# A change to a kernel

A Trainium2 kernel in raw Bass. Each change is traced through the code before it is run; then its result is given, and at the end why.

## The inputs

From the reference program:

~~~python
kernel_name = 'mk_flamingo_gated_d1_seqx_r4_4a05f3'
~~~

The reference program's inputs, by name, type and shape:

~~~text
x: float32 [16, 100, 256]
ctx_1024: float32 [16, 361, 256]
g_xattn: float32 [1]
g_ffn: float32 [1]
L0_xattn_Wq: float32 [256, 256]
L0_xattn_bq: float32 [256]
L0_xattn_Wk: float32 [256, 256]
L0_xattn_bk: float32 [256]
L0_xattn_Wv: float32 [256, 256]
L0_xattn_bv: float32 [256]
L0_xattn_Wh: float32 [256, 256]
L0_xattn_bh: float32 [256]
L0_ffn_norm_w: float32 [256]
L0_ffn_w1: float32 [1024, 256]
L0_ffn_w3: float32 [1024, 256]
L0_ffn_w2: float32 [256, 1024]
L0_ffn_gate_w: float32 [8, 256]
L0_ffn_a1: float32 [8, 16, 256]
L0_ffn_b1: float32 [8, 1024, 16]
L0_ffn_a3: float32 [8, 16, 256]
L0_ffn_b3: float32 [8, 1024, 16]
L0_ffn_a2: float32 [8, 16, 1024]
L0_ffn_b2: float32 [8, 256, 16]
~~~

## The kernel

This version passes the check below. Parts that the changes do not touch are left out, as marked.

~~~python
from contextlib import ExitStack
import concourse.bass as bass
from concourse import mybir
ALU = mybir.AluOpType
ACT = mybir.ActivationFunctionType
F32 = mybir.dt.float32
F32R = mybir.dt.float32r
U32 = mybir.dt.uint32
I32 = mybir.dt.int32
AX = mybir.AxisListType
B, S, D = 16, 100, 256
T, TP = 361, 362
H, DH = 16, 16
KT = D // 128
NQ = 4
T0 = [0, 121, 241]
TW = [121, 120, 120]
NT = len(T0)
UN = NQ * NT
VW = DH + 1
CS = 4 * S
NC = B // 4
E_, R, F = 8, 16, 1024
FT = F // 128
ER = E_ * R
LN_EPS, RMS_EPS = 1e-5, 1e-6
def spread(ap, axis, n):
    return ap.broadcast_to([n if i == axis else w for i, w in enumerate(ap.shape)])
def program(nc, x, ctxT, g_x, g_f, wqT, bq, wkT, bk, wvT, bv, whT, bh,
            norm_w, w1T, w3T, w2T, agT, b1T, b3T, a2T, b2T, out):
    es = ExitStack()
    with es:
        sb = lambda n, s, d=F32: es.enter_context(nc.sbuf_tensor(n, s, d))
        sem = lambda n: es.enter_context(nc.semaphore(n))
# ... lines 35 to 37 left out
        xs = sb("xs", [S, B, D])
        ident = sb("ident", [128, 128])
# ... lines 40 to 43 left out
        nmr = sb("nmr", [S, B])
        gx = sb("gx", [128, 1])
        tgx = sb("tgx", [128, 1])
        nw = sb("nw", [128, KT])
# ... lines 48 to 51 left out
        nms = sb("nms", [S, B])
        rt = sb("rt", [S, B])
        gi = sb("gi", [S, B], I32)
        erow_i = sb("erow_i", [128, 1], I32)
        erow_s = sb("erow_s", [128, 1], I32)
        erow = sb("erow", [128, 1])
        lg = sb("lg", [S, 4, E_])
        top = sb("top", [S, 4, 8])
# ... lines 60 to 66 stand in the diff
            wq = sb0("wq", [128, KT, D])
            xn = sb0("xn", [S, 8, D])
            xnT = sb0("xnT", [128, KT, B * S])
            qn = sb0("qn", [128, 2, 2, 4, KT, S], F32R)
# ... lines 71 to 78 stand in the diff
        wst = sba("wst", [128, 2, KT, D])
        wkv = sba("wkv", [128, 2, 2, KT, D], F32R)
        craw = sba("craw", [128, 2, KT, TP])
# ... lines 82 to 100 left out
        on = sba("on", [S, H, DH])
        xr = sba("xr", [S, D])
        ot = sba("ot", [128, KT, S])
# ... lines 104 to 110 stand in the diff
        uTh = sb("uTh", [ER, 2, CS], F32R)
        uTl = sb("uTl", [ER, 2, CS], F32R)
        wbT[0] = sb("wbT0", [128, 2, CS])
        sil = sb("sil", [128, 2, CS])
        uth[0] = sb("uth0", [ER, 4, CS], F32R)
        utl[0] = sb("utl0", [ER, 4, CS], F32R)
        mk[0] = sb("mk0", [ER, 2, CS])
        md = sb("md", [ER, CS])
        hb = sb("hb", [128, 2, CS])
        awh = sb("awh", [128, 2, 2, CS], F32R)
        awl = sb("awl", [128, 2, 2, CS], F32R)
# ... lines 122 to 124 left out
        tth[1] = sb("tth1", [128, KT, CS], F32R)
        ttl[1] = sb("ttl1", [128, KT, CS], F32R)
        with ExitStack() as half:
            zt = half.enter_context(nc.sbuf_tensor("zt", [ER, 2, CS], F32))
        fo = sb("fo", [128, 2, CS])
        zm = sb("zm", [ER, CS])
        mk[1] = sb("mk1", [ER, 2, CS])
        wbT[1] = sb("wbT1", [128, 2, CS])
        uth[1] = sb("uth1", [ER, 4, CS], F32R)
        utl[1] = sb("utl1", [ER, 4, CS], F32R)
        ps = [es.enter_context(nc.psum_tensor(f"bank{i}", [128, 512], F32)) for i in range(8)]
        pS, pT, pO, pP = ps[0:2], ps[2:5], ps[5], ps[6:8]
        pY, pU, pZ = ps[0:2], ps[2:4], ps[4:6]
        later = NC - 1
# ... lines 139 to 152 stand in the diff
                       (a2[:, fs], a2h[:, fs], a2l[:, fs]), (w2[:, fs], w2h[:, fs], w2l[:, fs])]
# ... lines 154 to 161 stand in the diff
        kst = [[sem(f"s_kst{i}_{g}") for g in range(4)] for i in range(3)]
        klst = [[sem(f"s_klst{i}_{g}") for g in range(4)] for i in range(3)]
        q_first = sem("s_q_first")
# ... lines 165 to 168 left out
        x_in = [sem(f"s_x_in{i}") for i in range(NC)]
# ... lines 170 to 175 left out
        def wait(eng, name, value):
            s = m[name] if isinstance(name, str) else name
            if isinstance(value, int) and value <= 0:
                return
            eng.wait_ge(s, value)
# ... lines 181 to 188 left out
        def _(sp):
            def x_load(c):
                sp.dma_start(xs[:, 4 * c:4 * c + 4, :], x[4 * c:4 * c + 4].rearrange("b s d -> s b d")).then_inc(x_in[c], 16)
            sp.dma_start(xs[:, 0:2, :], x[0:2].rearrange("b s d -> s b d")).then_inc(x_in[0], 16)
# ... lines 193 to 206 left out
            def body(i):
                if i == -2:
# ... lines 209 to 222 left out
                    sp.wait_ge(m["q_l"], 2 * KT)
                    for hl in range(2):
                        sp.dma_start(q_dram[hl, :, 0, KT * S:], qn[:, 0, hl, 1:].rearrange("p b j s -> p (b j s)").bitcast(F32)).then_inc(q_out[0], 16)
                if i == -1:
                    sp.wait_ge(m["q_l"], 3 * KT)
                    for hl in range(2):
                        sp.dma_start(q_dram[hl, :, 1, :], qn[:, 1, hl].rearrange("p b j s -> p (b j s)").bitcast(F32)).then_inc(q_out[1], 16)
                    sp.wait_ge(m["act_kh"], KT * 2)
# ... lines 231 to 234 left out
                    sp.dma_start(v_dram.rearrange("(h s) d -> h s d", h=H), spread(bv.rearrange("(h o d) -> h o d", h=H, o=1), 1, S)).then_inc(m["w_in"], 16)
                    sp.dma_start(wh[:], whT).then_inc(m["w_in"], 16)
                if has_o(i):
                    wait(sp, "dve_on", i)
                    sp.dma_start(o_dram[i - 1].rearrange("(h s) d -> s h d", h=H), on[:]).then_inc(m["xo"], 16)
                if has_k(i) and i >= 0:
                    wait(sp, "pe_st", i * UN)
                    sp.wait_ge(m["pe_s"], i * H + H)
                    sp.wait_ge(m["act_kh"], KT * (i + 3))
# ... lines 244 to 247 left out
                if i == 0:
                    sp.wait_ge(m["w_in"], 2 * 16)
                    sp.dma_start(xr[:], v_dram.rearrange("(r c) d -> r (c d)", c=H)).then_inc(m["xi"], 16)
                if has_o(i):
                    wait(sp, "xo", 16 * i)
                    wait(sp, "pe_onT", i)
# ... lines 254 to 263 stand in the diff
            pool.wait_ge(m["ident_ok"], 1)
            nc.gpsimd.affine_select(out=ident[:], in_=ident[:], compare_op=ALU.not_equal, fill=1.0, base=0,
                                    pattern=[[-1, 128]], channel_multiplier=1).then_inc(m["ident_ok"], 1)
            nc.gpsimd.iota(erow_i[:], pattern=[[0, 1]], base=0, channel_multiplier=1).then_inc(m["iota_ok"], 1)
            for n in range(3):
                nc.gpsimd.memset(QS[n][:].bitcast(F32), 0.0).then_inc(m["zero"], 1)
            def low_w(w):
                pool.wait_ge(m["wkv_h"], w + 1)
                nc.gpsimd.tensor_tensor(wkv[:, w, 1], wst[:, w], wkv[:, w, 0].bitcast(F32), ALU.subtract).then_inc(m["wkv_l"], 1)
            def ctx_low(b):
# ... lines 274 to 277 left out
                nc.gpsimd.tensor_tensor(cth[:, b % 2, 1], craw[:, b % 2], cth[:, b % 2, 0].bitcast(F32), ALU.subtract).then_inc(m["ctx_l"], 1)
# ... lines 279 to 340 left out
            def w_low(p):
                whole_w, high, low = pieces[p]
                pool.wait_ge(m["a_w"], p + 1)
                nc.gpsimd.tensor_tensor(low, whole_w, high.bitcast(F32), ALU.subtract).then_inc(m["p_w"], 1)
            def second(n):
                pool.wait_ge(m["d_mk"], 2 * n + 2)
                nc.gpsimd.tensor_tensor(md[:], mk[n % 2][:, 1], mk[n % 2][:, 0], ALU.subtract).then_inc(m["p_md"], 1)
            def second_u(n, low):
                pool.wait_ge(m["p_md"], n + 1)
                if low:
                    pool.wait_ge(m["d_ul"], 2 * n + 2)
                else:
                    pool.wait_ge(m["a_uh"], 2 * n + 2)
                nc.gpsimd.tensor_tensor((uth, utl)[low][n % 2][:, 2:4], (uTh, uTl)[low][:].bitcast(F32),
                                        spread(md[:].rearrange("p (o s) -> p o s", o=1), 1, 2), ALU.mult).then_inc(m["p_u1"], 1)
            def slot_low(g, slot):
                pool.wait_ge(m["a_awh"], 2 * g + slot + 1)
                nc.gpsimd.tensor_tensor(awl[:, g % 2, slot], hb[:, slot], awh[:, g % 2, slot].bitcast(F32), ALU.subtract).then_inc(m["p_awl"], 1)
            def sum_low(g):
                pool.wait_ge(m["a_sh"], g + 1)
                nc.gpsimd.tensor_tensor(awsl[:, g % 2], aws[:], awsh[:, g % 2].bitcast(F32), ALU.subtract).then_inc(m["p_sl"], 1)
# ... lines 362 to 373 left out
            w_low(5)
            w_low(6)
            for g in range(NC * FT):
                c, f = g // FT, g % FT
# ... lines 378 to 389 stand in the diff
                    if f == 6:
                        second_u(c + 1, 1)
        @block.scalar
        def _(act):
            act.dma_start(xs[:, 2:4, :], x[2:4].rearrange("b s d -> s b d")).then_inc(x_half, 16)
# ... lines 395 to 399 left out
            def high_w(w):
                wait(act, ("wk_in", "wv_in")[w], (32, 16)[w])
                nc.scalar.activation(wkv[:, w, 0], wst[:, w], ACT.Copy).then_inc(m["wkv_h"], 1)
            def ctx_high():
                act.wait_ge(ctx_in[1], 16)
                act.wait_ge(m["craw_ok"], 1)
                nc.scalar.activation(cth[:, 1, 0], craw[:, 1], ACT.Copy).then_inc(m["ctx_ha"], 1)
            def turned(n):
                act.wait_ge(m["xnT_t"], n + 1)
                nc.scalar.activation(xnT[:, :, 2 * n * S:2 * (n + 1) * S].rearrange("p k (b s) -> p b k s", b=2),
                                     (pT[2], pO)[n % 2][:, 0:2 * KT * S].rearrange("p (b k s) -> p b k s", b=2, k=KT),
                                     ACT.Copy).then_inc(m["xnT_ok"], 1)
# ... lines 412 to 498 left out
            def w_high(p):
                whole_w, high, low = pieces[p]
                if p == 0:
                    act.wait_ge(m["fw_in"], 11 * 16)
                    act.wait_ge(m["pe_v"], NT * B)
                    act.wait_ge(m["pe_st"], (B - 2) * UN)
                nc.scalar.activation(high, whole_w, ACT.Copy).then_inc(m["a_w"], 1)
            def normed_x(n, k):
                b = 4 * n + k
                act.wait_ge(m["nw"], 13 if n < 2 else 26)
                wait(act, "pe_t1", 2 * n)
                nc.scalar.activation(tx[:, k], xs[:, b, :], ACT.Identity, bias=nms[:, b:b + 1], scale=scl[:, b:b + 1]).then_inc(m["a_tx"], 1)
            def tokens_high(n, j):
                act.wait_ge(m["pe_t1"], 2 * n + j + 1)
                if n == 0:
                    act.wait_ge(m["pe_st"], (B - 2) * UN)
                bank = pX[n][j]
# ... lines 516 to 529 stand in the diff
                wait(act, "d_hb", n - 1)
                nc.scalar.activation(sil[:, slot], pU[0][:, 0:CS], ACT.Silu).then_inc(m["a_sil"], 1)
            def slot_high(g, slot):
                act.wait_ge(m["d_aw"], 2 * g + slot + 1)
                wait(act, "pe_z", g - 1)
                nc.scalar.activation(awh[:, g % 2, slot], hb[:, slot], ACT.Copy).then_inc(m["a_awh"], 1)
            def sum_high(g):
                act.wait_ge(m["d_aws"], g + 1)
                wait(act, "pe_fy", g - 1)
                nc.scalar.activation(awsh[:, g % 2], aws[:], ACT.Copy).then_inc(m["a_sh"], 1)
            def out_half(c):
                act.wait_ge(m["pe_b2"], 2 * c + 1)
                nc.scalar.activation(fo[:, 0], pY[0][:, 0:CS], ACT.Copy).then_inc(m["a_fo"], 1)
            def body(i):
# ... lines 544 to 549 left out
                if has_o(i):
                    wait(act, "pe_pv", i * UN)
                    wait(act, "pe_oT", i - 1)
                    nc.scalar.activation(osb[:].rearrange("p q s -> p (q s)"), pO[:, 0:CS], ACT.Copy).then_inc(m["act_o"], 1)
# ... lines 554 to 593 left out
                if i == 0:
# ... lines 595 to 597 left out
                    nc.scalar.activation(tgf[:], gf[:], ACT.Tanh).then_inc(m["tgf_ok"], 1)
                if i == 1:
                    q_store(3)
                if i == B - 3:
                    for k in range(4):
                        normed_x(0, k)
                if i == B - 2:
# ... lines 605 to 639 stand in the diff
            nc.vector.memset(va[:, :, :, :, DH:VW], 1.0).then_inc(m["va_ok"], 1)
            nc.vector.memset(craw[:, :, :, T:TP], 0.0).then_inc(m["craw_ok"], 1)
# ... lines 642 to 649 left out
            def stat(c):
                dve.wait_ge(x_in[c], 16)
                for b in range(4 * c, 4 * c + 4):
                    if b == 2:
                        dve.wait_ge(x_half, 16)
                    nc.vector.bn_stats(stats[:, b, :], xs[:, b, :]).then_inc(m["st0"], 1)
            def spread_of(n, b0, b1):
# ... lines 657 to 660 left out
                nc.vector.tensor_scalar(rv[:, b0:b1], mv[:, b0:b1, 1], LN_EPS, None, ALU.add).then_inc(m["st2"], 1)
                dve.wait_ge(m["st2"], n + 1)
                nc.vector.reciprocal(rv[:, b0:b1], rv[:, b0:b1]).then_inc(m["st3"], 1)
            def shift_of(n, b0, b1):
                dve.wait_ge(m["rstd_ok"], n + 1)
                nc.vector.scalar_tensor_tensor(nmr[:, b0:b1], mv[:, b0:b1, 0], -1.0, rstd[:, b0:b1], ALU.mult, ALU.mult).then_inc(m["nmr_ok"], 1)
# ... lines 667 to 683 left out
            def variance(b):
                dve.wait_ge(m["dve_x1"], b + 1)
                nc.vector.bn_stats(stats[:, b, :], xs[:, b, :]).then_inc(m["g0"], 1)
                dve.wait_ge(m["g0"], b + 1)
                nc.vector.bn_aggr(mv[:, b, :], stats[:, b, :]).then_inc(m["g1"], 1)
            def root(group, k):
                r = slice(group * (B // 2), (group + 1) * (B // 2))
                if k:
                    wait(dve, "nw", 13 * group + k)
                else:
                    wait(dve, "g1", (group + 1) * (B // 2))
# ... lines 695 to 706 left out
                else:
                    last = nc.vector.scalar_tensor_tensor(scl[:, r], rt[:, r], 1.5, scl[:, r], ALU.add, ALU.mult)
                last.then_inc(m["nw"], 1)
            def tokens_low(n, j):
                dve.wait_ge(m["a_tth"], 2 * n + j + 1)
                bank = pX[n][j]
                nc.vector.scalar_tensor_tensor(ttl[n % 2][:, j], bank[:, 0:CS], nw[:, j:j + 1], tth[n % 2][:, j].bitcast(F32),
# ... lines 714 to 720 stand in the diff
                wait(dve, "pe_w", n)
                for k in range(4):
                    nc.vector.max(top[:, k], lg[:, k]).then_inc(m["d_max"], 1)
                for k in range(4):
                    dve.wait_ge(m["d_max"], 4 * n + k + 1)
                    nc.vector.max_index(topi[:, k], top[:, k], lg[:, k]).then_inc(m["d_idx"], 1)
# ... lines 727 to 736 stand in the diff
            def masks(n):
                dve.wait_ge(m["pe_ix"], n + 1)
                for slot in range(2):
                    nc.vector.tensor_scalar(mk[n % 2][:, slot], bI[n][slot][:, 0:CS], erow[:, 0:1], 2.0,
                                            ALU.is_equal, ALU.mult).then_inc(m["d_mk"], 1)
            def first_u(n, low):
                dve.wait_ge(m["d_mk"], 2 * n + 2)
                dve.wait_ge(m["d_ul"], 2 * n + 2)
                nc.vector.tensor_tensor((uth, utl)[low][n % 2][:, 0:2], (uTh, uTl)[low][:].bitcast(F32),
                                        spread(mk[n % 2][:, 0:1], 1, 2), ALU.mult).then_inc(m["d_u0"], 1)
            def gated(g, slot):
                n = 2 * g + slot
                dve.wait_ge(m["a_sil"], n + 1)
                dve.wait_ge(m["pe_h3"], n + 1)
                wait(dve, "a_awh", n - 1)
                wait(dve, "p_awl", n - 1)
                nc.vector.tensor_tensor(hb[:, slot], sil[:, slot], pU[1][:, 0:CS], ALU.mult).then_inc(m["d_hb"], 1)
            def weighted(g, slot):
# ... lines 755 to 767 stand in the diff
                for slot in range(2):
                    nc.vector.tensor_tensor(zt[:, slot], pZ[slot][:, 0:CS], mk[c % 2][:, slot], ALU.mult).then_inc(m["d_zt"], 1)
                dve.wait_ge(m["d_zt"], 2 * c + 2)
                wait(dve, "pe_b2", 2 * c)
                nc.vector.tensor_tensor(zm[:], zt[:, 0], zt[:, 1], ALU.add).then_inc(m["d_zm"], 1)
            def out_half(c):
                dve.wait_ge(m["pe_b2"], 2 * c + 2)
                nc.vector.tensor_copy(fo[:, 1], pY[1][:, 0:CS]).then_inc(m["d_fo"], 1)
            def added(c, pair):
                dve.wait_ge(m["pe_out"], 2 * c + pair + 1)
                xb = xs[:, 4 * c + 2 * pair:4 * c + 2 * pair + 2, :].rearrange("p b d -> p (b d)")
                nc.vector.scalar_tensor_tensor(xb, ps[6 + pair][0:S, 0:2 * D], tgf[0:S, :], xb, ALU.mult, ALU.add).then_inc(m["f_out"], 1)
# ... lines 780 to 783 left out
            def quotient(i):
# ... lines 785 to 787 left out
                nc.vector.tensor_tensor(on[:], o3[:, :, 0:DH], spread(rz[:].rearrange("p (h o) -> p h o", o=1), 2, DH),
                                        ALU.mult).then_inc(m["dve_on"], 1)
# ... lines 790 to 792 left out
            def first_sum(i):
                dve.wait_ge(m["pe_y"], i)
                wait(dve, "xb_ok", i - 1)
                nc.vector.scalar_tensor_tensor(xs[:, i - 2, :], pP[1][0:S, 0:D], tgx[0:S, :], xs[:, i - 2, :],
                                               ALU.mult, ALU.add).then_inc(m["dve_x1"], 1)
# ... lines 798 to 805 left out
            nc.vector.tensor_scalar(erow_s[:], erow_i[:], 4, None, ALU.logical_shift_right).then_inc(m["erow_s"], 1)
            dve.wait_ge(m["erow_s"], 1)
            nc.vector.tensor_copy(erow[:], erow_s[:]).then_inc(m["erow_ok"], 1)
# ... lines 809 to 855 left out
            def body(i):
# ... lines 857 to 896 left out
                if has_y(i):
                    turned_o(i)
# ... lines 899 to 907 stand in the diff
                if i == 1:
                    dve.wait_ge(m["pe_y"], 1)
                    dve.wait_ge(m["tg_ok"], 1)
                    nc.vector.tensor_tensor(bhs[:], pP[1][0:S, 0:D], bhs[:], ALU.add).then_inc(m["bh_ok"], 1)
                    dve.wait_ge(m["bh_ok"], 1)
                    nc.vector.tensor_scalar(tbh[:], bhs[:], tgx[0:S, :], None, ALU.mult).then_inc(m["tbh_ok"], 1)
# ... lines 914 to 926 left out
            dve.wait_ge(m["tgf_ok"], 1)
            for g in range(NC * FT):
                c, f = g // FT, g % FT
                more = c + 1 < NC
                gated(g, 0)
                if g == 0:
                    shares(B)
# ... lines 934 to 942 stand in the diff
                    for k in range(5):
                        if 5 * (f - 4) + k < 13:
# ... lines 945 to 951 stand in the diff
                    low_rank(c - 1)
# ... lines 953 to 962 stand in the diff
                    variance(15)
                if more and f == 2:
                    tokens_low(c + 1, 0)
                    tokens_low(c + 1, 1)
                if more and f == 3:
                    logits(c + 1)
                    best_two(c + 1)
                if more and f == 4:
# ... lines 971 to 982 stand in the diff
        @block.tensor
        def _(pe):
            mm = nc.tensor.matmul
# ... lines 986 to 1063 left out
            def pv_unit(b, u):
                n = b * UN + u
                q, t = u // NT, u % NT
                if u == 0:
                    wait(pe, "act_o", b)
                    pe.wait_ge(m["act_v"], NT * (b + 1))
                pe.wait_ge(m["act_e"], n + 1)
                for g in range(4):
                    last = mm(pO[32 * g:32 * g + VW, q * S:(q + 1) * S], va[0:TW[t], b % 3, t, 4 * q + g, :],
                              pt[0:TW[t], u, g * S:(g + 1) * S], start=t == 0, stop=t == NT - 1)
                last.then_inc(m["pe_pv"], 1)
# ... lines 1075 to 1084 left out
            def on_turn(i):
# ... lines 1086 to 1092 left out
                for j in range(KT):
                    last = nc.tensor.transpose(pP[1][:, j * S:(j + 1) * S],
                                               xr[:, j * 128:(j + 1) * 128], ident[0:S, 0:S])
                last.then_inc(m["pe_onT"], 1)
            def y_proj(i):
                wait(pe, "dve_ot", i)
                if i == 1:
                    pe.wait_ge(m["w_in"], 2 * 16)
# ... lines 1101 to 1107 stand in the diff
                    if j == 0:
                        pe.wait_ge(m["act_c"], 2 * (B - 1))
                    else:
                        pe.wait_ge(m["d_ttl"], 1)
# ... lines 1112 to 1115 left out
                pe.wait_ge(m["a_tx"], 4 * n + 4)
                for k in range(4):
                    last = nc.tensor.transpose(bank[:, k * S:(k + 1) * S], tx[:, k, j * 128:(j + 1) * 128], ident[0:S, 0:S])
                last.then_inc(m["pe_t1"], 1)
            def gate(n):
                if n == 0:
                    pe.wait_ge(m["p_w"], 1)
# ... lines 1123 to 1132 stand in the diff
                    if a and n:
                        pe.wait_ge(m["d_lg"], n + 1)
                    elif a:
                        pe.wait_ge(m["act_c"], 2 * B)
                    for t, (hw, hc) in enumerate(TERMS):
# ... lines 1138 to 1140 left out
                    last.then_inc(m["pe_u"], 1)
            def index_turn(n):
                pe.wait_ge(m["d_ul"], 2 * n + 2)
                pe.wait_ge(m["d_ix"], n + 1)
                for slot in range(2):
                    for k in range(4):
                        last = nc.tensor.transpose(bI[n][slot][:, k * S:(k + 1) * S], spread(pk[:, slot, k:k + 1], 1, 128), ident[0:S, 0:S])
# ... lines 1148 to 1157 stand in the diff
                fs = slice(f * 128, (f + 1) * 128)
                if g == 0:
# ... lines 1160 to 1166 stand in the diff
                    wait(pe, "d_hb", 2 * g)
                for t, (hw, hc) in enumerate(TERMS):
                    for j in range(KT):
                        mm(pU[a][:, 0:CS], up_w[a][hw][:, j, fs], tt[hc][c % 2][:, j, :], start=t + j == 0, stop=False)
                if f == 0 and a == 0:
                    pe.wait_ge(m["d_u0"], 2 * c + 2)
                for t, (hw, hc) in enumerate(TERMS):
                    last = mm(pU[a][:, 0:CS], up_b[a][hw][:, fs], ut[hc][c % 2][:, a, :], start=False, stop=t == 2)
                last.then_inc(m[("pe_h1", "pe_h3")[a]], 1)
            def delta(g, a):
                c, f = g // FT, g % FT
                fs = slice(f * 128, (f + 1) * 128)
                if a == 0:
                    pe.wait_ge(m["a_sil"], 2 * g + 1)
                else:
                    pe.wait_ge(m["d_hb"], 2 * g + 1)
                if f == 0 and a == 0:
                    pe.wait_ge(m["p_u1"], 2 * c + 2)
                for t, (hw, hc) in enumerate(TERMS):
                    last = mm(pU[a][:, 0:CS], up_b[a][hw][:, fs], ut[hc][c % 2][:, 2 + a, :], start=False, stop=t == 2, skip_group_check=True)
                last.then_inc(m[("pe_h1", "pe_h3")[a]], 1)
            def low(g):
                c, f = g // FT, g % FT
                if g == 0:
                    pe.wait_ge(m["act_o"], B)
                    pe.wait_ge(m["p_w"], 6)
# ... lines 1193 to 1199 stand in the diff
                        mm(pZ[slot][:, 0:CS], w[:, f, :], awh[:, g % 2, slot], start=f + hw == 0, stop=False)
                pe.wait_ge(m["p_awl"], 2 * g + 2)
                for slot in range(2):
                    last = mm(pZ[slot][:, 0:CS], a2h[:, f, :], awl[:, g % 2, slot], start=False, stop=f == FT - 1)
                last.then_inc(m["pe_z"], 1)
            def down(g, half):
                c, f = g // FT, g % FT
                ds = slice(half * 128, (half + 1) * 128)
                if f == 0 and c:
# ... lines 1209 to 1224 stand in the diff
                    mm(pY[half][:, 0:CS], b2s[:, half * 128:(half + 1) * 128], zm[:], start=False, stop=True).then_inc(m["pe_b2"], 1)
# ... lines 1226 to 1232 stand in the diff
                        last = nc.tensor.transpose(ps[6 + k // 2][0:S, col:col + 128], fo[:, half, k * S:(k + 1) * S], ident[:])
                    if k % 2:
                        last.then_inc(m["pe_out"], 1)
            for _ in range(34):
                nc.tensor.transpose(pP[0][:, 0:128], ident[:], ident[:])
# ... lines 1238 to 1290 left out
            def body(i):
# ... lines 1292 to 1321 left out
                    k_part(b, 1, 3, 6)
                if has_s(i):
                    s_head(i + 1, 4)
# ... lines 1325 to 1334 stand in the diff
                    o_turn(i)
                if i == B - 1:
                    u_proj(0)
# ... lines 1338 to 1347 left out
                    v_part(b, 0, 3, 6)
                if has_s(i):
                    s_head(i + 1, 8)
# ... lines 1351 to 1360 stand in the diff
                    wait(pe, "act_v", NT * b + 1)
                    v_part(b, 1, 0, 3)
# ... lines 1363 to 1375 left out
                if i == B - 1:
                    index_turn(0)
# ... lines 1378 to 1387 stand in the diff
                    on_turn(i)
                if has_k(i):
# ... lines 1390 to 1392 left out
                    s_head(i + 1, 13)
                if has_k(i):
# ... lines 1395 to 1400 stand in the diff
                    s_head(i + 1, 15)
                    pv_unit(i, 0)
                    pv_unit(i, 1)
                    pv_unit(i, 2)
                    pv_unit(i, 3)
                    pv_unit(i, 4)
                    pv_unit(i, 5)
                    pv_unit(i, 6)
                    pv_unit(i, 7)
                    pv_unit(i, 8)
                    pv_unit(i, 9)
                    pv_unit(i, 10)
# ... lines 1413 to 1422 stand in the diff
                up(g, 0)
                up(g, 1)
                if g == 0:
# ... lines 1426 to 1438 stand in the diff
                if g:
                    down(g - 1, 1)
                if g < 2:
                    on_turn(B + g)
                if c and f == 1:
                    out_turn(c - 1)
                if n < NC:
# ... lines 1446 to 1451 left out
                        u_proj(n)
                    if f == 5:
# ... lines 1454 to 1464 stand in the diff
    import concourse.bacc as bacc
    from concourse.bass_utils import run_bass_kernel_spmd
# ... lines 1467 to 1495 left out
~~~

## The check

Each version is built for the chip and then run in the instruction-level simulator with its race detector on. The run must end, and the outputs must be finite and agree with the reference within bounds. A version can fail by a data race, a semaphore race, a deadlock, NaN or inf, wrong values, a read of memory that it has not written, or a refusal by the build. The simulator fills memory that was never written with NaN and refuses most reads of bytes that still belong to an earlier tile.

## Change 1, to the kernel above

~~~diff
--- before.py
+++ after.py
@@ -60,7 +60,7 @@
         topi = sb("topi", [S, 4, 8], U32)
         dm = sb("dm", [S, 4])
         th = sb("th", [S, 4])
-        pk = sb("pk", [S, 4, 4])
+        pk = sb("pk", [S, 2, 4])
         tx = sb("tx", [S, 4, D])
         with ExitStack() as early:
             sb0 = lambda n, s, d=F32: early.enter_context(nc.sbuf_tensor(n, s, d))
@@ -71,8 +71,12 @@
         shapes = (("w1", [128, KT, F]), ("w3", [128, KT, F]), ("b1s", [ER, F]), ("b3s", [ER, F]), ("a2", [128, FT, ER]),
                   ("ag", [128, KT, E_ + 2 * ER]), ("w2", [128, FT, D]))
         with ExitStack() as whole:
-            w1, w3, b1s, b3s, a2, ag, w2 = [whole.enter_context(nc.sbuf_tensor(n, sh, F32)) for n, sh in shapes]
-        w1l, w3l, b1l, b3l, a2l, agl, w2l = [sb(n + "l", sh, F32R) for n, sh in shapes]
+            w1, w3, b1s, b3s, a2 = [whole.enter_context(nc.sbuf_tensor(n, sh, F32)) for n, sh in shapes[0:5]]
+            whole.enter_context(nc.sbuf_tensor("ag_gap", shapes[5][1], F32))
+            ag, w2 = [whole.enter_context(nc.sbuf_tensor(n, sh, F32)) for n, sh in shapes[5:7]]
+        w1l, w3l, b1l, b3l, a2l = [sb(n + "l", sh, F32R) for n, sh in shapes[0:5]]
+        agx = sb("agx", [128, 2, KT, E_ + 2 * ER], F32R)
+        w2l = sb("w2l", shapes[6][1], F32R)
         b2s = sb("b2s", [ER, D])
         mid = ExitStack()
         sba = lambda n, s, d=F32: mid.enter_context(nc.sbuf_tensor(n, s, d))
@@ -104,7 +108,6 @@
         mid.close()
         w1h, w3h, b1h, b3h, a2h = [sb(n + "h", sh, F32R) for n, sh in shapes[0:5]]
         w2h = sb("w2h", [128, FT, D], F32R)
-        agh = sb("agh", [128, KT, E_ + 2 * ER], F32R)
         tth, ttl, uth, utl, mk, wbT = [[None] * 2 for _ in range(6)]
         tth[0] = sb("tth0", [128, KT, CS], F32R)
         ttl[0] = sb("ttl0", [128, KT, CS], F32R)
@@ -139,14 +142,15 @@
         bG = [ps[6]] + [ps[6]] * later
         bU = [(ps[1], ps[0])] + [(ps[7], ps[6])] * later
         bI = [(ps[6], ps[1])] + [(ps[6], ps[7])] * later
-        bW = [(ps[0], ps[6])] + [(ps[6], ps[7])] * later
+        bW = [ps[0]] + [ps[6]] * later
         pX = [(ps[6], ps[6])] + [ps[6:8]] * later
         row_bank = lambda b, half: ps[0] if (b, half) == (B - 1, 1) else pP[(1, 0)[half]]
+        LAST = NC * FT - 1
         TERMS = ((0, 0), (1, 0), (0, 1))
         up_w, up_b = ((w1h, w1l), (w3h, w3l)), ((b1h, b1l), (b3h, b3l))
         lo_half, hi_half = slice(0, F // 2), slice(F // 2, F)
         lo_f, hi_f = slice(0, FT // 2), slice(FT // 2, FT)
-        pieces = [(ag[:], agh[:], agl[:])]
+        pieces = [(ag[:], agx[:, 0], agx[:, 1])]
         for cs, fs in ((lo_half, lo_f), (hi_half, hi_f)):
             pieces += [(w1[:, :, cs], w1h[:, :, cs], w1l[:, :, cs]), (w3[:, :, cs], w3h[:, :, cs], w3l[:, :, cs]),
                        (b1s[:, cs], b1h[:, cs], b1l[:, cs]), (b3s[:, cs], b3h[:, cs], b3l[:, cs]),
@@ -154,8 +158,8 @@
         names = ("wq_in wk_in wv_in w_in sm_in cr_a cr_b xo xi zero craw_ok ident_ok st0 st1 st2 st3 rstd_ok nmr_ok xb_ok xn_ok xn1_ok xnT_t xnT_ok ones va_ok "
                  "q_mm q_h q_l tg_ok bh_ok tbh_ok wkv_h wkv_l ctx_ha ctx_h ctx_l pe_k act_kh dve_kl pe_v act_v "
                  "pe_cT act_c pe_s dve_s pe_st act_e pe_pv act_o pe_oT dve_rz dve_on pe_onT dve_ot pe_y dve_x1 done "
-                 "fw_in iota_ok erow_s erow_ok tgf_ok g0 g1 nw a_w p_w a_tx pe_t1 a_tth d_ttl pe_g d_lg d_max d_idx d_dm d_ix a_th d_wk "
-                 "pe_u a_uh d_ul pe_ix d_mk p_md pe_w a_wb d_u0 p_u1 pe_h1 pe_h3 a_sil d_hb d_aw a_awh p_awl d_aws a_sh p_sl "
+                 "fw_in iota_ok erow_s erow_ok tgf_ok g0 g1 nw a_w p_w a_tx pe_t1 a_tth d_ttl pe_g d_lg d_max d_idx d_dm d_ix d_w silu_ok a_th "
+                 "pe_u a_uh d_ul pe_ix d_mk p_md pe_w d_wb d_u0 p_u1 pe_h1 pe_h3 a_sil d_hb d_aw a_awh p_awl d_aws a_sh p_sl d_al "
                  "pe_z d_zt d_zm pe_fy pe_b2 a_fo d_fo pe_out f_out").split()
         m = {n: sem("s_" + n) for n in names}
         QD = 6 * 16
@@ -254,10 +258,10 @@
                     sp.dma_start(xr[:], o_dram[i - 1].rearrange("(r c) d -> r (c d)", c=H)).then_inc(m["xi"], 16)
             for i in STEPS:
                 body(i)
-            for b in range(B):
+            for b in range(0, B, 2):
                 sp.wait_ge(m["f_out"], b // 2 + 1)
-                sp.dma_start(out[b], xs[:, b, :]).then_inc(m["done"], 16)
-            sp.wait_ge(m["done"], 16 * B)
+                sp.dma_start(out[b:b + 2].rearrange("b s d -> s b d"), xs[:, b:b + 2, :]).then_inc(m["done"], 16)
+            sp.wait_ge(m["done"], 16 * (B // 2))
         @block.gpsimd
         def _(pool):
             nc.gpsimd.memset(ident[:], 0.0).then_inc(m["ident_ok"], 1)
@@ -378,12 +382,9 @@
                 if c + 1 < NC and f == 6:
                     second_u(c + 1, 0)
                 slot_low(g, 0)
-                slot_low(g, 1)
-                sum_low(g)
-                if c == 0:
-                    if f < 3:
-                        w_low(7 + 2 * f)
-                        w_low(8 + 2 * f)
+                if g < LAST:
+                    slot_low(g, 1)
+                    sum_low(g)
                 if c + 1 < NC:
                     if f == 5:
                         second(c + 1)
@@ -516,14 +517,11 @@
                 nc.scalar.activation(tth[n % 2][:, j], bank[:, 0:CS], ACT.Copy, scale=nw[:, j:j + 1]).then_inc(m["a_tth"], 1)
             def halves_of_weight(n):
                 act.wait_ge(m["d_dm"], n + 1)
+                wait(act, "pe_w", n)
                 nc.scalar.activation(th[:], dm[:], ACT.Tanh, scale=0.5).then_inc(m["a_th"], 1)
             def u_high(n, a):
                 act.wait_ge(m["pe_u"], 2 * n + a + 1)
                 nc.scalar.activation(uTh[:, a], bU[n][a][:, 0:CS], ACT.Copy).then_inc(m["a_uh"], 1)
-            def weight_rows(n):
-                act.wait_ge(m["pe_w"], n + 1)
-                for slot in range(2):
-                    nc.scalar.activation(wbT[n % 2][:, slot], bW[n][slot][:, 0:CS], ACT.Copy).then_inc(m["a_wb"], 1)
             def silu(g, slot):
                 n = 2 * g + slot
                 act.wait_ge(m["pe_h1"], n + 1)
@@ -605,35 +603,40 @@
                     w_high(3)
                 if i == B - 1:
                     w_high(6)
+                    nc.scalar.activation(sil[:, 0, 0:1], sil[:, 0, 0:1], ACT.Silu).then_inc(m["silu_ok"], 1)
             for i in range(0, B + 2):
                 body(i)
-            weight_rows(0)
             for g in range(NC * FT):
                 c, f = g // FT, g % FT
                 more = c + 1 < NC
                 silu(g, 0)
-                if c == 0 and f < 3:
-                    w_high(7 + 2 * f)
-                    w_high(8 + 2 * f)
-                if more and f < 2:
+                if more and f < 2 and g:
                     normed_x(c + 1, 2 * f)
                     normed_x(c + 1, 2 * f + 1)
                 if more and f == 4:
                     halves_of_weight(c + 1)
                 if c and f == 1:
                     out_half(c - 1)
-                slot_high(g, 0)
+                if g:
+                    slot_high(g, 0)
                 silu(g, 1)
+                if g == 0:
+                    slot_high(g, 0)
                 slot_high(g, 1)
-                sum_high(g)
+                if g < LAST:
+                    sum_high(g)
+                if c == 0 and f < 3:
+                    w_high(7 + 2 * f)
+                    w_high(8 + 2 * f)
+                if g == 0:
+                    normed_x(1, 0)
+                    normed_x(1, 1)
                 if more and f == 2:
                     tokens_high(c + 1, 0)
                     tokens_high(c + 1, 1)
                 if more and f == 4:
                     u_high(c + 1, 0)
                     u_high(c + 1, 1)
-                if more and f == 6:
-                    weight_rows(c + 1)
             out_half(NC - 1)
         @block.vector
         def _(dve):
@@ -714,7 +717,7 @@
                                                ALU.mult, ALU.subtract).then_inc(m["d_ttl"], 1)
             def logits(n):
                 dve.wait_ge(m["pe_g"], n + 1)
-                nc.vector.tensor_copy(lg[:].rearrange("p b e -> p (b e)"), bG[n][0:S, 0:4 * E_]).then_inc(m["d_lg"], 1)
+                nc.vector.tensor_reduce(lg[:], bG[n][0:S, 0:8 * E_].rearrange("p (b h e) -> p b e h", b=4, h=2), AX.X, ALU.add).then_inc(m["d_lg"], 1)
             def best_two(n):
                 dve.wait_ge(m["d_lg"], n + 1)
                 wait(dve, "a_th", n)
@@ -727,10 +730,14 @@
                 nc.vector.tensor_tensor(dm[:].rearrange("p (b o) -> p b o", o=1), top[:, :, 0:1], top[:, :, 1:2], ALU.subtract).then_inc(m["d_dm"], 1)
                 dve.wait_ge(m["d_idx"], 4 * n + 4)
                 nc.vector.tensor_copy(pk[:, 0:2].rearrange("p q b -> p b q"), topi[:, :, 0:2]).then_inc(m["d_ix"], 1)
+            def w_low(p):
+                whole_w, high, low = pieces[p]
+                dve.wait_ge(m["a_w"], p + 1)
+                nc.vector.tensor_tensor(low, whole_w, high.bitcast(F32), ALU.subtract).then_inc(m["d_w"], 1)
             def weights_of_two(n):
-                dve.wait_ge(m["a_th"], n + 1)
+                dve.wait_ge(m["pe_w"], n + 1)
                 for slot, half in ((0, 0.5), (1, -0.5)):
-                    nc.vector.tensor_scalar(pk[:, 2 + slot], th[:], half, 0.5, ALU.mult, ALU.add).then_inc(m["d_wk"], 1)
+                    nc.vector.tensor_scalar(wbT[n % 2][:, slot], bW[n][:, 0:CS], half, 0.5, ALU.mult, ALU.add).then_inc(m["d_wb"], 1)
             def u_low(n, a):
                 dve.wait_ge(m["a_uh"], 2 * n + a + 1)
                 nc.vector.tensor_tensor(uTl[:, a], bU[n][a][:, 0:CS], uTh[:, a].bitcast(F32), ALU.subtract).then_inc(m["d_ul"], 1)
@@ -755,13 +762,21 @@
                 n = 2 * g + slot
                 dve.wait_ge(m["d_hb"], n + 1)
                 if g % FT == 0 and slot == 0:
-                    dve.wait_ge(m["a_wb"], 2 * (g // FT) + 2)
+                    dve.wait_ge(m["d_wb"], 2 * (g // FT) + 2)
                 nc.vector.tensor_tensor(hb[:, slot], hb[:, slot], wbT[g // FT % 2][:, slot], ALU.mult).then_inc(m["d_aw"], 1)
             def summed(g):
                 dve.wait_ge(m["d_aw"], 2 * g + 2)
                 wait(dve, "a_sh", g)
                 wait(dve, "p_sl", g)
                 nc.vector.tensor_tensor(aws[:], hb[:, 0], hb[:, 1], ALU.add).then_inc(m["d_aws"], 1)
+            def slot_low_last():
+                dve.wait_ge(m["a_awh"], 2 * LAST + 2)
+                dve.wait_ge(m["pe_z"], LAST - 1)
+                nc.vector.tensor_tensor(awl[:, LAST % 2, 1], hb[:, 1], awh[:, LAST % 2, 1].bitcast(F32), ALU.subtract).then_inc(m["d_al"], 1)
+            def low_rank_last(slot):
+                dve.wait_ge(m["pe_z"], LAST + slot + 1)
+                dve.wait_ge(m["pe_out"], 2 * (NC - 1))
+                nc.vector.tensor_tensor(zt[:, slot], pZ[slot][:, 0:CS], mk[(NC - 1) % 2][:, slot], ALU.mult).then_inc(m["d_zt"], 1)
             def low_rank(c):
                 dve.wait_ge(m["pe_z"], FT * (c + 1))
                 wait(dve, "pe_out", 2 * c)
@@ -899,9 +914,9 @@
                 if i == B - 2:
                     tokens_low(0, 1)
                 if i == B - 1:
-                    weights_of_two(0)
                     first_u(0, 0)
                     first_u(0, 1)
+                    weights_of_two(0)
                 if has_s(i):
                     head(i + 1, 13)
                     head(i + 1, 14)
@@ -934,9 +949,9 @@
                     quotient(B)
                 if g == 1:
                     first_sum(B)
+                weighted(g, 0)
                 if g == 2:
                     first_sum(B + 1)
-                weighted(g, 0)
                 if c and f == 1:
                     out_half(c - 1)
                 if c == 0 and 4 <= f < 7:
@@ -945,7 +960,8 @@
                             root(1, 5 * (f - 4) + k)
                 gated(g, 1)
                 weighted(g, 1)
-                summed(g)
+                if g < LAST:
+                    summed(g)
                 if g < 2:
                     turned_o(B + g)
                 if c and f == 0:
@@ -953,10 +969,13 @@
                 if c and f == 1:
                     added(c - 1, 0)
                     added(c - 1, 1)
-                if g == 0:
+                if c == 0 and f < 3:
+                    w_low(7 + 2 * f)
+                    w_low(8 + 2 * f)
+                if g == 1:
                     variance(11)
                     variance(12)
-                if g == 1:
+                if g == 2:
                     variance(13)
                     variance(14)
                 if g == 3:
@@ -971,12 +990,17 @@
                     u_low(c + 1, 0)
                     u_low(c + 1, 1)
                 if more and f == 5:
-                    weights_of_two(c + 1)
                     masks(c + 1)
                     first_u(c + 1, 0)
                 if more and f == 6:
                     first_u(c + 1, 1)
-            low_rank(NC - 1)
+                    weights_of_two(c + 1)
+            low_rank_last(0)
+            slot_low_last()
+            low_rank_last(1)
+            dve.wait_ge(m["d_zt"], 2 * NC)
+            dve.wait_ge(m["pe_b2"], 2 * (NC - 1))
+            nc.vector.tensor_tensor(zm[:], zt[:, 0], zt[:, 1], ALU.add).then_inc(m["d_zm"], 1)
             out_half(NC - 1)
             added(NC - 1, 0)
             added(NC - 1, 1)
@@ -1101,7 +1125,7 @@
                 for k in range(KT):
                     last = mm(pP[1][0:S, 0:D], ot[:, k, :], wh[:, k, :], start=k == 0, stop=k == KT - 1)
                 last.then_inc(m["pe_y"], 1)
-            tt, ut, agw = (tth, ttl), (uth, utl), (agh, agl)
+            tt, ut, agw = (tth, ttl), (uth, utl), (agx[:, 0], agx[:, 1])
             def token_turn(n, j):
                 bank = pX[n][j]
                 if n == 0:
@@ -1123,10 +1147,12 @@
                     pe.wait_ge(m["dve_s"], H * B)
                 pe.wait_ge(m["d_ttl"], 2 * n + 2)
                 for k in range(4):
-                    for t, (hw, hc) in enumerate(TERMS):
-                        for j in range(KT):
-                            last = mm(bG[n][0:S, k * E_:(k + 1) * E_], tt[hc][n % 2][:, j, k * S:(k + 1) * S],
-                                      agw[hw][:, j, 0:E_], start=t + j == 0, stop=t + j == 3)
+                    cs, both = slice(k * S, (k + 1) * S), slice(2 * k * E_, 2 * (k + 1) * E_)
+                    one = slice(2 * k * E_, (2 * k + 1) * E_)
+                    mm(bG[n][0:S, both], tth[n % 2][:, 0, cs], agx[:, :, 0, 0:E_], start=True, stop=False)
+                    for j in range(KT):
+                        mm(bG[n][0:S, one], ttl[n % 2][:, j, cs], agx[:, 0, j, 0:E_], start=False, stop=False)
+                    last = mm(bG[n][0:S, both], tth[n % 2][:, 1, cs], agx[:, :, 1, 0:E_], start=False, stop=True)
                 last.then_inc(m["pe_g"], 1)
             def u_proj(n):
                 for a in range(2):
@@ -1148,10 +1174,9 @@
                 last.then_inc(m["pe_ix"], 1)
             def weight_turn(n):
                 pe.wait_ge(m["d_mk"], 2 * n + 2)
-                pe.wait_ge(m["d_wk"], 2 * n + 2)
-                for slot in range(2):
-                    for k in range(4):
-                        last = nc.tensor.transpose(bW[n][slot][:, k * S:(k + 1) * S], spread(pk[:, 2 + slot, k:k + 1], 1, 128), ident[0:S, 0:S])
+                pe.wait_ge(m["a_th"], n + 1)
+                for k in range(4):
+                    last = nc.tensor.transpose(bW[n][:, k * S:(k + 1) * S], spread(th[:, k:k + 1], 1, 128), ident[0:S, 0:S])
                 last.then_inc(m["pe_w"], 1)
             def up(g, a):
                 c, f = g // FT, g % FT
@@ -1160,7 +1185,7 @@
                     pe.wait_ge(m["act_e"], B * UN)
                     pe.wait_ge(m["p_w"], 5)
                 if g == FT // 2:
-                    pe.wait_ge(m["p_w"], 11)
+                    pe.wait_ge(m["d_w"], 4)
                 if a == 0:
                     wait(pe, "a_sil", 2 * g)
                 else:
@@ -1193,7 +1218,7 @@
                 elif f == 0:
                     pe.wait_ge(m["d_zt"], 2 * c)
                 if g == FT // 2:
-                    pe.wait_ge(m["p_w"], 12)
+                    pe.wait_ge(m["d_w"], 5)
                 pe.wait_ge(m["a_awh"], 2 * g + 2)
                 for slot in range(2):
                     for hw, w in enumerate((a2h, a2l)):
@@ -1209,16 +1234,42 @@
                     pe.wait_ge(m[("a_fo", "d_fo")[half]], c)
                 if half == 0:
                     if g == 0:
-                        pe.wait_ge(m["a_wb"], 2)
+                        pe.wait_ge(m["d_wb"], 2)
                         pe.wait_ge(m["p_w"], 7)
                     if g == FT // 2:
-                        pe.wait_ge(m["p_w"], 13)
+                        pe.wait_ge(m["d_w"], 6)
                     pe.wait_ge(m["a_sh"], g + 1)
                     pe.wait_ge(m["p_sl"], g + 1)
                 for t, (hw, hc) in enumerate(TERMS):
                     last = mm(pY[half][:, 0:CS], (w2h, w2l)[hw][:, f, ds], (awsh, awsl)[hc][:, g % 2], start=f + t == 0, stop=False)
                 if half:
                     last.then_inc(m["pe_fy"], 1)
+            def low_last(slot):
+                f = FT - 1
+                pe.wait_ge(m["a_awh"], 2 * LAST + slot + 1)
+                for w in (a2h, a2l):
+                    mm(pZ[slot][:, 0:CS], w[:, f, :], awh[:, LAST % 2, slot], start=False, stop=False)
+                if slot:
+                    pe.wait_ge(m["d_al"], 1)
+                else:
+                    pe.wait_ge(m["p_awl"], 2 * LAST + 1)
+                mm(pZ[slot][:, 0:CS], a2h[:, f, :], awl[:, LAST % 2, slot], start=False, stop=True).then_inc(m["pe_z"], 1)
+            def down_last(slot):
+                for half in range(2):
+                    ds = slice(half * 128, (half + 1) * 128)
+                    for t, (hw, hc) in enumerate(TERMS):
+                        mm(pY[half][:, 0:CS], (w2h, w2l)[hw][:, FT - 1, ds], (awh, awl)[hc][:, LAST % 2, slot], start=False, stop=False)
+            def out_turn_last():
+                pe.wait_ge(m["d_wb"], 2 * NC)
+                pe.wait_ge(m["a_fo"], NC)
+                for k in range(4):
+                    nc.tensor.transpose(ps[6 + k // 2][0:S, k % 2 * D:k % 2 * D + 128], fo[:, 0, k * S:(k + 1) * S], ident[:])
+                pe.wait_ge(m["d_fo"], NC)
+                for k in range(4):
+                    col = k % 2 * D + 128
+                    last = nc.tensor.transpose(ps[6 + k // 2][0:S, col:col + 128], fo[:, 1, k * S:(k + 1) * S], ident[:])
+                    if k % 2:
+                        last.then_inc(m["pe_out"], 1)
             def down_low(c):
                 pe.wait_ge(m["d_zm"], c + 1)
                 for half in range(2):
@@ -1226,7 +1277,7 @@
             def out_turn(c):
                 pe.wait_ge(m["a_fo"], c + 1)
                 pe.wait_ge(m["d_fo"], c + 1)
-                pe.wait_ge(m["a_wb"], 2 * min(c + 2, NC))
+                pe.wait_ge(m["d_wb"], 2 * min(c + 2, NC))
                 for k in range(4):
                     for half in range(2):
                         col = k % 2 * D + half * 128
@@ -1325,10 +1376,6 @@
                 st_unit(i, 3)
                 st_unit(i, 4)
                 st_unit(i, 5)
-                if i == B - 1:
-                    pv_unit(i, 0)
-                    pv_unit(i, 1)
-                    pv_unit(i, 2)
                 if has_s(i):
                     s_head(i + 1, 5)
                 if has_o(i):
@@ -1351,10 +1398,6 @@
                 st_unit(i, 6)
                 st_unit(i, 7)
                 st_unit(i, 8)
-                if i == B - 1:
-                    pv_unit(i, 3)
-                    pv_unit(i, 4)
-                    pv_unit(i, 5)
                 if has_s(i):
                     s_head(i + 1, 9)
                 if has_k(i):
@@ -1378,10 +1421,6 @@
                 st_unit(i, 9)
                 st_unit(i, 10)
                 st_unit(i, 11)
-                if i == B - 1:
-                    pv_unit(i, 6)
-                    pv_unit(i, 7)
-                    pv_unit(i, 8)
                 if has_s(i):
                     s_head(i + 1, 12)
                 if has_y(i):
@@ -1395,6 +1434,8 @@
                     v_part(b, 2, 3, 6)
                 if has_s(i):
                     s_head(i + 1, 14)
+                if i == B - 1:
+                    weight_turn(0)
                 if has_y(i):
                     y_proj(i)
                 if has_s(i):
@@ -1413,10 +1454,8 @@
                     pv_unit(i, 11)
             for i in range(0, B):
                 body(i)
-            weight_turn(0)
-            pv_unit(B - 1, 9)
-            pv_unit(B - 1, 10)
-            pv_unit(B - 1, 11)
+            for u in range(UN):
+                pv_unit(B - 1, u)
             for g in range(NC * FT):
                 c, f = g // FT, g % FT
                 n = c + 1
@@ -1426,13 +1465,13 @@
                     o_turn(B)
                 if g == 1:
                     y_proj(B)
-                if g == 2:
-                    y_proj(B + 1)
                 if c and f == 1:
                     down_low(c - 1)
                 if g:
                     low(g - 1)
                 delta(g, 0)
+                if g == 2:
+                    y_proj(B + 1)
                 if g:
                     down(g - 1, 0)
                 delta(g, 1)
@@ -1454,11 +1493,12 @@
                         index_turn(n)
                     if f == 6:
                         weight_turn(n)
-            low(NC * FT - 1)
-            down(NC * FT - 1, 0)
-            down(NC * FT - 1, 1)
+            low_last(0)
+            down_last(0)
+            low_last(1)
+            down_last(1)
             down_low(NC - 1)
-            out_turn(NC - 1)
+            out_turn_last()
 INPUTS = ("x ctxT g_x g_f wqT bq wkT bk wvT bv whT bh norm_w w1T w3T w2T agT b1T b3T a2T b2T").split()
 def kernel(**inputs):
     import numpy as np
~~~

### Trace

1. Hunks in order.
- `pk` halves to [S,2,4].
- `ag_gap` is placed before `ag`, and `agx` [128,2,KT,264] replaces `agl` and `agh`.
- `bW` becomes one bank per n, `LAST` = 31, and `pieces[0]` points into `agx`.
- Semaphores: `a_wb`, `d_wk` go; `d_w`, `silu_ok`, `d_wb`, `d_al` come.
- Output DMAs take two batches each.
- Pool drops `w_low(7..12)` and the last `slot_low(g, 1)`/`sum_low`.
- Act: `th` guard on `pe_w`, no `weight_rows`, a one-column Silu on `sil`, reordered g loop.
- DVE: `logits` by `tensor_reduce`, `w_low`, `weights_of_two` out of PSUM, `slot_low_last`, `low_rank_last`, moved `variance` and `first_sum`.
- PE: `gate` with doubled columns, `weight_turn` on `th` and moved into body(B-1), `low_last`, `down_last`, `out_turn_last`, `pv_unit(B-1, *)` moved after the body loop, `y_proj(B+1)` later.

2. Layout. Bytes per partition: w1 8192, w3 8192, b1s, b3s, a2 4096 each, so the gap is at 28672 to 30784, `ag` at 30784 to 32896, `w2` from 32896. In the second pass `agx` covers 28672 to 32896, so `agx[:, 1]` coincides with `ag`, and `w2l` with `w2`. The in-place low subtraction still lines up. `agx[:, 0]` is first written by `w_high(0)` behind `fw_in` 11*16. Later tiles move by 2112 bytes. The total cannot be formed.

3. `gate`. For k=0, `both` is columns 0:16 and `one` is 0:8. The first matmul starts 16 columns with tth j=0 against (high, low); two ttl matmuls add to columns 0:8 whose bits are set; the last adds tth j=1 to all 16. k=3 ends at column 64, as `0:8 * E_` reads. A later k's start clears only bits, and earlier k groups are already complete. The reduction over h gives high·high + low·high + high·low, the three TERMS. VectorE may read fp32 from PSUM. Values stand.

4. Weights. Transposing `th` and applying ±0.5·th + 0.5 afterwards equals the old rows. `weight_turn(0)` writes ps[0], where `u_proj(0)` a=1 was; `index_turn(0)`, earlier on PE, waits `d_ul` 2, so the reads are over. `down(0, 0)` writes ps[0] after `d_wb` 2. For later n, ps[6] is free of mask reads by `d_mk` 2n+2, and `out_turn` waits `d_wb`. Is `th` rewritten too soon? `wait(act, "pe_w", n)` closes that.

5. Could body(B-1) deadlock? PE `weight_turn(0)` needs `d_mk` 2 and `a_th` 1; masks need `pe_ix` 1 from the earlier `index_turn(0)`. DVE issues `first_u` before waiting `pe_w` 1. The placement of `masks(0)` is left out; nothing printed makes a cycle.

6. `w_low` on DVE. Pieces 7 to 12 give `d_w` 1 to 6; `up` at g=4 waits 4 (w1, w3, b1, b3), `low` 5 (a2), `down` 6 (w2). At g=0 Act runs `w_high(7)` after `sum_high(0)`, which needs `d_aws` 1, issued by DVE before its `w_low`. At g=2 `a_w` reaches 13 for `w_low(12)`. No cycle.

7. g loop. At g=0 Act runs silu 0, silu 1, then slot_high 0, 1; `gated(0, 1)` waits `a_awh` 0, so nothing blocks. At g=2 `y_proj(B+1)` follows `delta(2, 0)`, needing `a_sil` 5; DVE's `first_sum(B+1)` follows `weighted(2, 0)`, needing only `pe_h3` 5 from `up(2, 1)`. `variance(14)` needs `dve_x1` 15, given at g=1; `variance(15)` runs at g=3, before `root` at f=4.

8. Tail. `low(30)` leaves `pe_z` at 31; `low_last` gives 32 and 33, matching `LAST + slot + 1`. `slot_low(31, 0)` gives `p_awl` 63 = 2*31+1. `slot_low_last` overwrites the buffer of g=29, guarded by `pe_z` 30. `down_last` sums both slots against w2, equal to the former sum. `zt` shares bytes with `fo`; `pe_out` 6 guards the write, and `fo` is written only after `zm`, through `pe_b2`. `pe_out` ends at 8. SP: 8 DMAs, 16*8 in the final wait. All closes.

9. The added Act line in body(B-1): `nc.scalar.activation(sil[:, 0, 0:1], sil[:, 0, 0:1], ACT.Silu)`. Who writes `sil` first? Apart from that line itself, its only printed writer is `silu(g, slot)`, whose first trip (g=0) comes after the whole `for i in range(0, B + 2)` loop. Body(B-1) is i=15, before that. So column 0 of `sil` slot 0 is read before any write under that name. It is meant to bring the Silu table in early: the Trainium skill's ScalarE page puts a switch to another set at about 2.7 µs, but a table load does not fill the operand.

10. Which bytes are these? `sil` is allocated after `mid.close()`. Past the stack base lie w1h to w2h, 36864 bytes, then tth0, ttl0, uTh, uTl and wbT0 at 3200 each, so `sil` starts near 52864. `mid` holds wst, wkv, craw (18080) and then left-out tiles including cth, pt and va. If those reach this offset, the bytes still belong to an earlier `mid` tile and the read is refused; if not, they were never written and hold NaN. Either way it is an uninitialised read on every schedule. Could an unseen line write `sil`? In the passing code only `silu` and `gated` needed it, and `silu_ok` has no printed wait. A left-out initialisation cannot be excluded, but no printed line shows one.

11. A second place: all `pv_unit(B - 1, u)` now issue after the body loop, while DVE's `first_u(0, *)` and `weights_of_two(0)` write uth0, utl0 and wbT0 inside body(B-1). Those sit on former `mid` bytes. If `pt` or `va` lies under them, a PE read of units 0 to 8, formerly earlier, is unordered with the write. The deciding offsets are in left-out lines, so it remains possible only. The Silu's own write carries the same exposure.

12. Weighing. The arithmetic, bank handovers and tail counts hold. The certain fault is the Silu reading `sil` before any write; it comes at i=15 on Act with no schedule dependence. An overlap race on `mid` bytes ranks second. The forecast is a failure on a read of memory not written, or still another tile's.

Verdict before the run: it reads memory that it has not written, or goes out of bounds (chance of passing: 15 in 100).

### Result

The version read memory that it had not written, or went out of bounds.

~~~text
RuntimeError: Attempt to read data for sbuf tensor sil (id: 89) accessed memory that's potentially conflicting with
  - kn (line 82, 
~~~

## Trying a fix

Step 9 found this fault and step 10 its bytes: tensor `sil` (id 89) is read over `kn`, allocated through the `sba` lambda, line 82 of the failing version; the message is cut there. The table preload can use an initialised, idle operand outside `mid`; `gf`, after its Tanh, serves.

~~~diff
--- before.py
+++ after.py
@@ -604,5 +604,6 @@
                 if i == B - 1:
                     w_high(6)
-                    nc.scalar.activation(sil[:, 0, 0:1], sil[:, 0, 0:1], ACT.Silu).then_inc(m["silu_ok"], 1)
+                    act.wait_ge(m["tgf_ok"], 1)
+                    nc.scalar.activation(gf[:], gf[:], ACT.Silu).then_inc(m["silu_ok"], 1)
             for i in range(0, B + 2):
                 body(i)
~~~

The Tanh at i == 0 already reads all of `gf`, so it is loaded, and the wait for `tgf_ok` orders the overwrite after that read. DVE uses `tgf`, not `gf`. `sil` is no longer touched in body(B-1), so its write over `kn` goes too. A reader of `gf` in a left-out line is unlikely. The larger risk is step 11: the moved `pv_unit` calls may race with writes over former `mid` bytes. No space or count changes. Chance of passing: 80 in 100.

The patched version passed the check.

The run shows that no read of unwritten or foreign bytes is refused any more and that the moved `pv_unit` calls raise no race in the simulator; the patched version was not run on a chip. The patch cures the fault and keeps the early Silu, giving up only the value of `gf`. Two points rest on left-out lines, so they were guessed: that `gf` lies outside `mid`, and that nothing reads it later.

## Why change 1 failed

The check gives the rule: it "refuses most reads of bytes that still belong to an earlier tile". A tile allocated after `mid.close()` therefore has to be written before a read such as this Silu's. Before the change the first printed access to `sil` was the write in `silu(0, 0)`, after the body loop.

On a chip the value is discarded, since `silu(0, 0)` overwrites the whole slot. The line's write, however, would spoil `kn` or a neighbour if the tile were still needed; the printed lines do not settle that.

The trace in hindsight. The forecast was right, by the right cause. Step 9 decided it, by finding that `silu` first runs after the body loop; step 10 places `sil` correctly (36864 + 5 × 3200 = 52864). Its choice between another tile's bytes and NaN rested on left-out tiles; the message settles it as another tile's.

Step 2 is false in "Later tiles move by 2112 bytes". `agh` is removed, so from `tth0` on the 2112 bytes cancel. `pk` also shrinks by 32 bytes, so `mid` and `w1h` to `w2h` move by 2080 before any padding. The fault does not depend on this. Step 7 is too narrow in "needing only `pe_h3` 5": `gated(2, 0)`, before `weighted(2, 0)`, also waits for `a_sil` 5, `a_awh` 3 and `p_awl` 3, though none of these needs `y_proj(B + 1)`, so its conclusion holds.

Step 11 rested on left-out offsets. The patched version keeps the moved `pv_unit(B - 1, u)` calls and passed, so in the simulator that doubt closes; the Silu's own write to `sil` is gone there.

To carry over. When a warm-up instruction is added to load an activation table early, check that its operands are already written and do not lie in a tile allocated over a closed scope's bytes whose first write comes later.
